# A change to a kernel

A Trainium2 kernel in raw Bass. Each change is traced through the code before it is run; then its result is given, and at the end why.

## The inputs

From the reference program:

~~~python
kernel_name = 'mk_lm_tower_d1_tok_ids2048_r4_72dcc9'
~~~

The reference program's inputs, by name, type and shape:

~~~text
x: int32 [32, 256]
L0_tok_weight: float32 [32000, 512]
L0_tok_extra: float32 [4, 512]
L0_attn_W_act: float32 [512, 1024]
L0_attn_W_val: float32 [512, 512]
L0_attn_W_rec: float32 [512, 1024]
L0_ffn_weight: float32 [512, 512]
L0_ffn_rram_variation: float32 [512, 512]
~~~

## The kernel

This version passes the check below. Parts that the changes do not touch are left out, as marked.

~~~python
from contextlib import ExitStack
import numpy as np
import concourse.bass as bass
from concourse import mybir
ALU = mybir.AluOpType
ACT = mybir.ActivationFunctionType
AX = mybir.AxisListType
F32 = mybir.dt.float32
F16 = mybir.dt.float16
I32 = mybir.dt.int32
P = 128
BATCH, SEQ, DIM, VOCAB, EXTRA = 32, 256, 512, 32000, 4
TOKENS = BATCH * SEQ
BLOCK = 512
NBLK = TOKENS // BLOCK
NSEQ = BLOCK // SEQ
TT = BLOCK // P
KT = DIM // P
PAIRS = KT // 2
SLOTS = 5
EPS = 1e-5
X_SCALE = 256.0
KV_SCALE = 2.0 ** 14
W_EXP = 12
EXP_MASK = 0x7F800000
TWO_PI = float(np.float32(2 * np.pi))
HALF_PI = float(np.float32(np.pi / 2))
PI_IN = 3.1415925
X_THRESHOLD, W_THRESHOLD, W_LEVEL = 0.33, 0.2, 0.6
D1, E, D3 = range(3)
ODD_FIRST = (1, 0, 3, 2)
def phase_steps():
    steps, total = np.zeros(SEQ, np.float32), 0.0
    for t in range(SEQ):
        want = ((t + 1) % 8) * np.pi / 4
        if want > np.pi:
            want -= 2 * np.pi
        steps[t] = np.float32(want - total)
        total += float(steps[t])
    return steps
def tower_kernel(nc, ids, table, w_act, w_val, w_rec, w_ffn, w_var, steps, out):
    with ExitStack() as ctx:
        def sb(name, shape, dt=F32):
            return ctx.enter_context(nc.sbuf_tensor(name, shape, dt))
        def sem(name):
            return ctx.enter_context(nc.semaphore(name))
        bank = [ctx.enter_context(nc.psum_tensor(f"bank{b}", [P, 512], F32)) for b in range(8)]
        step_row = sb("step_row", [P, SEQ])
        half = sb("half", [P, 2, TT])
        half_pi = sb("half_pi", [P, 1])
        rows = sb("rows", [P, TOKENS // P], I32)
        ones = sb("ones", [P, P])
        wact = [sb(f"wact_{n}", [P, 3, KT, DIM], F16) for n in ("hi", "lo")]
        wrec = [sb(f"wrec_{n}", [P, 3, KT, DIM], F16) for n in ("hi", "lo")]
        wval = [sb(f"wval_{n}", [P, KT, DIM], F16) for n in ("hi", "lo")]
        wffn = [sb(f"wffn_{n}", [P, KT, DIM], F16) for n in ("hi", "lo")]
        h = sb("h", [P, SLOTS, TT, DIM])
        xo = sb("xo", [P, NSEQ, DIM])
        xe = sb("xe", [P, NSEQ, DIM])
        xs = sb("xs", [P, NSEQ, DIM])
        x16 = [sb(f"x16_{n}", [P, 3, NSEQ, DIM], F16) for n in ("hi", "lo")]
        xT = [[sb(f"xT_{n}{b}", [P, 3, NSEQ, KT, P], F16) for n in ("hi", "lo")] for b in range(2)]
        chain = sb("chain", [P, 3, PAIRS, 2, BLOCK])
        z, ab, cd = [chain[:, n, :, :, :] for n in range(3)]
        kv = [sb(f"kv_{n}", [P, PAIRS, 2, BLOCK], F16) for n in ("hi", "lo")]
        r4 = sb("r4", [P, TT, DIM])
# ... lines 67 to 77 left out
        act_nat = chain[:, 0:2, :, :, :].rearrange("p n r c t -> p (n r c t)")
        act_sum = cd.rearrange("p r c t -> p (r c t)")
# ... lines 80 to 84 left out
        sign = wffn[1][:, :, :].rearrange("p k c -> p (k c)")
        def two_tap(nat):
            return nat.rearrange("p (k j c) -> p k j c", k=KT, j=2)
        d3_first = r4[:, 0:NSEQ, :]
        def by_k(flat):
            return flat.rearrange("p (k c) -> p k c", k=KT)
        ACT_W, REC_W, VAL_W, FFN_W = range(4)
        chunk_max = sb("chunk_max", [P, 2, KT])
        amax = sb("amax", [P, 4])
        amax_pos = sb("amax_pos", [P, 4])
        pow2 = sb("pow2", [P, 4])
        wscale = sb("wscale", [P, 4])
        unscale = sb("unscale", [P, 4])
        UNSCALE = [2.0 ** -W_EXP / X_SCALE] * 2 + [2.0 ** -W_EXP / KV_SCALE, 2.0 ** -W_EXP * 0.5]
        s_ids, s_ones, s_steps, s_woken = sem("s_ids"), sem("s_ones"), sem("s_steps"), sem("s_pow_woken")
        s_halfpi = sem("s_half_pi")
        s_const, s_zero, s_marked = sem("s_constants"), sem("s_shift_zeroed"), sem("s_banks_marked")
        s_wact = [sem(f"s_wact_loaded{k}") for k in range(KT)]
        s_wrec = [sem(f"s_wrec_loaded{k}") for k in range(KT)]
# ... lines 104 to 107 left out
        s_sc = [sem(f"s_scale_steps{w}") for w in range(4)]
        s_wsum, s_tap = [sem("s_act_sum"), sem("s_rec_sum")], sem("s_act_sum_pool")
        s_ve_even, s_rstd_even, s_nb_even = sem("s_ve_even"), sem("s_rstd_even"), sem("s_nbias_even")
        s_whi = [sem(f"s_w_hi{w}") for w in range(4)]
# ... lines 112 to 119 left out
        s_xo, s_xe, s_shift = sem("s_odd_rows"), sem("s_even_rows"), sem("s_shifted")
        s_d3, s_d1 = sem("s_d3"), sem("s_d1")
        s_hi = [sem(f"s_x_hi{n}") for n in range(3)]
        s_lo = [sem(f"s_x_lo{n}") for n in range(3)]
        s_xT = [[sem(f"s_xT{n}{a}") for a in range(2)] for n in range(3)]
# ... lines 125 to 141 left out
        LAST = NBLK - 1
        def has(j):
            return 0 <= j < NBLK
        @block.sync
        def _(sp):
            def load(nat, w, k, done):
                sp.dma_start(two_tap(nat)[:, k, :, :],
                             w.rearrange("(j k p) c -> k p j c", j=2, p=P)[k, :, :, :]).then_inc(done, 16)
            def shift(j):
                sp.wait_ge(s_xo, 2 * j + 2)
                if j > 0:
                    sp.wait_ge(s_d1, j)
                else:
                    sp.wait_ge(s_zero, 1)
                    sp.wait_ge(s_marked, 2)
                sp.dma_start(xs[1:113, :, :], xo[0:112, :, :]).then_inc(s_shift, 16)
                sp.dma_start(xs[113:128, :, :], xo[112:127, :, :]).then_inc(s_shift, 16)
            def x_transpose(j, kind, a):
                sp.wait_ge((s_hi, s_lo)[a][kind], j + 1)
                if j >= 2:
                    sp.wait_ge(s_rps, 4 * (j - 2) + 4)
                sp.dma_start_transpose(
                    xT[j % 2][a][:, kind, :, :, :].rearrange("p s k t -> p (s k) t"),
                    x16[a][:, kind, :, :].rearrange("p s c -> p (s c)")).then_inc(s_xT[kind][a], 16)
            def x_transposes(j):
                for kind in (E, D3, D1):
                    for a in range(2):
                        x_transpose(j, kind, a)
            def q_transpose(j, t):
                sp.wait_ge(s_q, 4 * j + t + 1)
                if j > 0:
                    sp.wait_ge(s_fps, 4 * (j - 1) + t + 1)
                sp.dma_start_transpose(qT[:, t, :, :], q[:, t, :]).then_inc(s_qT[t], 16)
            def store(j):
                sp.wait_ge(s_fin, 4 * j + 4)
                sp.dma_start(out_v[j, :, :, :],
                             h[:, j % SLOTS, :, :].rearrange("p (s e) d -> p s (e d)", e=2))\
                    .then_inc(s_out, 16)
            sp.dma_start(rows[:, :], ids[:, :]).then_inc(s_ids, 16)
            for k in range(KT):
                load(act_nat, w_act, k, s_wact[k])
            sp.dma_start(step_row[:, :], steps[:, :]).then_inc(s_steps, 16)
            x_transpose(0, E, 0)
            x_transpose(0, E, 1)
            shift(0)
            x_transpose(0, D3, 0)
            x_transpose(0, D3, 1)
            x_transpose(0, D1, 0)
            x_transpose(0, D1, 1)
            sp.dma_start(by_k(val_nat), w_val.rearrange("(k p) c -> p k c", p=P)).then_inc(s_wval, 16)
            for i in range(NBLK):
                if has(i + 1):
# ... lines 194 to 214 left out
        def _(pool):
            def gather(j):
                for t in (0, 2, 1, 3) if j == 0 else range(TT):
                    pool.indirect_dma_start(
                        h[:, j % SLOTS, t, :], None, table,
                        bass.IndirectOffsetOnAxis(ap=rows[:, TT * j + t:TT * j + t + 1], axis=0),
                    ).then_inc(s_first[t] if j == 0 else s_gath[j % SLOTS], 16)
            def inverse_std(j):
                pool.wait_ge(s_ve[0], j + 1)
                pool.wait_ge(s_xo, 2 * j)
                pool.wait_ge(s_xe, 2 * j)
                pool.tensor_tensor(rstd[:, :], ve[0][:, :], half[:, 0, :], ALU.pow).then_inc(s_rstd, 1)
            def plain_std(j):
                pool.wait_ge(s_ve[1], j + 1)
                pool.tensor_tensor(std[:, :], ve[1][:, :], half[:, 1, :], ALU.pow).then_inc(s_std, 1)
            pool.memset(xs[:, :, :], 0.0).then_inc(s_zero, 1)
            pool.memset(half[:, 0, :], -0.5).then_inc(s_const, 1)
            pool.memset(half[:, 1, :], 0.5).then_inc(s_const, 1)
            pool.wait_ge(s_const, 2)
            pool.tensor_tensor(std[:, :], half[:, 1, :], half[:, 1, :], ALU.pow).then_inc(s_woken, 1)
            pool.wait_ge(s_ids, 16)
            gather(0)
# ... lines 237 to 240 left out
            pool.wait_ge(s_ve_even, 1)
            pool.tensor_tensor(rstd[:, 0:TT:2], ve[0][:, 0:TT:2], half[:, 0, 0:TT:2], ALU.pow).then_inc(s_rstd_even, 1)
            pool.wait_ge(s_ve[0], 1)
            pool.tensor_tensor(rstd[:, 1:TT:2], ve[0][:, 1:TT:2], half[:, 0, 1:TT:2], ALU.pow).then_inc(s_rstd, 1)
            gather(1)
            for k in range(KT):
                pool.wait_ge(s_wrec[k], 16)
            pool.wait_ge(s_lo[D1], 1)
            pool.tensor_tensor(by_k(rec_sum), two_tap(rec_nat)[:, :, 0, :], two_tap(rec_nat)[:, :, 1, :],
                               ALU.add).then_inc(s_wsum[1], 1)
            inverse_std(1)
            for i in range(NBLK):
                if i == 0:
                    pool.wait_ge(s_wlo[REC_W], 3)
                    for a in range(2):
                        pool.wait_ge(s_xT[D1][a], 32)
                    pool.dma_start(by_k(ffn_nat), w_ffn.rearrange("(k p) c -> p k c", p=P)).then_inc(s_wffn, 16)
                    gather(2)
                    pool.wait_ge(s_wlo[VAL_W], 1)
                    pool.dma_start(by_k(var_nat), w_var.rearrange("(k p) c -> p k c", p=P)).then_inc(s_wvar, 16)
                    gather(3)
                if i == 2:
# ... lines 263 to 276 left out
        def _(pe):
            PARTS = ((0, 0), (0, 1), (1, 0))
            MOVING_LO_LAST = ((0, 0), (1, 0), (0, 1))
            WEIGHT_LO_FIRST_BLOCK = ((0, 0), (0, 1), (1, 0))
            FINISH = (WEIGHT_LO_FIRST_BLOCK[-1], MOVING_LO_LAST[-1])
            WEIGHT_LO_LAST = ((0, 0), (0, 1), (1, 0))
            def act_part(i, p, kind, e, a, b, two):
                c = 2 * p + two
                dst = bank[4 + 2 * p + e][:, two * SEQ:(two + 1) * SEQ]
                for k in range(KT):
                    ins = pe.matmul(dst.rearrange("p (s t) -> p s t", s=NSEQ),
                                    wact[a][:, kind, k, c * P:(c + 1) * P],
                                    xT[i % 2][b][:, kind, :, k, :],
                                    start=(kind == E and two == 0 and a == 0 and b == 0 and k == 0),
                                    stop=(kind != E and two == 1 and (a, b) == FINISH[i > 0] and k == KT - 1),
                                    skip_group_check=True)
                return ins
            def act_term(i, p, kind, e):
                for two in range(2):
                    for a, b in MOVING_LO_LAST:
                        if two == 0 and p == 0 and a == 0:
                            pe.wait_ge(s_xT[kind][b], 16 * (i + 1))
                        ins = act_part(i, p, kind, e, a, b, two)
                return ins
            def first_act_term(kind, e, n_hi, n_lo, done):
                for a, b in WEIGHT_LO_FIRST_BLOCK:
                    if a == 0:
                        pe.wait_ge(s_xT[kind][b], 16)
                        pe.wait_ge(s_whi[ACT_W], n_hi)
                    else:
                        pe.wait_ge(s_wlo[ACT_W], n_lo)
                    for p in range(PAIRS):
                        if kind == D3 and a == 0 and b == 0:
                            pe.wait_ge(s_acopy, p + 1)
                        act_part(0, p, kind, e, a, b, 0)
                        ins = act_part(0, p, kind, e, a, b, 1)
                        if a == 1:
                            ins.then_inc(done, 1)
            def bound(w):
                pe.wait_ge(s_amax[w], 1)
                pe.matmul(bank[w % 3][:, 0:1], ones[:, :], amax[:, w:w + 1], start=True, stop=True)\
                    .then_inc(s_bound[w], 1)
            def act_shared(i):
                for p in range(PAIRS):
                    pe.wait_ge(s_rsig, 4 * (i - 1) + 2 * p + 2)
                    act_term(i, p, E, 0).then_inc(s_ashare, 1)
            def act_rest(i, p):
                pe.wait_ge(s_acopy, 2 * i + p + 1)
                act_term(i, p, D3, 1).then_inc(s_aps, 1)
                if i == 2 and p == 1:
                    pe.wait_ge(s_t, 1)
                    bound(FFN_W)
                act_term(i, p, D1, 0).then_inc(s_aps, 1)
# ... lines 330 to 340 left out
            def rec_product(i):
                for s in range(NSEQ):
                    pe.wait_ge(s_z, 4 * i + 2 * s + 2)
                    rec_term(i, s, E, 0, 1).then_inc(s_rshare, 1)
                for s in range(NSEQ):
                    pe.wait_ge(s_rcopy, 2 * i + s + 1)
                    rec_term(i, s, D3, 1, 2).then_inc(s_rps, 1)
                    rec_term(i, s, D1, 0, 3).then_inc(s_rps, 1)
# ... lines 349 to 362 left out
            def ffn_product(j, t):
# ... lines 364 to 368 left out
                for k in range(KT):
                    for b in (0, 1):
                        ins = pe.matmul(bank[t + 4 * (j == LAST)][:, :], qT[:, t, k, :], wffn[b][:, k, :],
                                        start=(n == 0), stop=(n == 2 * KT - 1))
                        n += 1
                ins.then_inc(s_fps, 1)
            pe.wait_ge(s_zero, 1)
            for b in (5, 7):
                pe.matmul(bank[b][:, :], xs[:, 0, 0:P // 2].bitcast(F16), xs[:, 1, 0:DIM // 2].bitcast(F16),
                          start=True, stop=True).then_inc(s_marked, 1)
            pe.wait_ge(s_ones, 1)
            bound(ACT_W)
            first_act_term(E, 0, 2, 2, s_ashare)
            first_act_term(D3, 1, 4, 3, s_aps_odd)
            bound(REC_W)
            first_act_term(D1, 0, 5, 4, s_aps_even)
# ... lines 385 to 414 left out
        def _(act):
            def load(nat, w, k, done):
                act.dma_start(two_tap(nat)[:, k, :, :],
                              w.rearrange("(j k p) c -> k p j c", j=2, p=P)[k, :, :, :]).then_inc(done, 16)
            def weight_hi(w, dst, src):
                act.activation(dst, src, ACT.Identity, scale=wscale[:, w:w + 1]).then_inc(s_whi[w], 1)
            def norm(j, t, dst, done):
                act.activation(dst, h[:, j % SLOTS, t, :], ACT.Identity,
                               bias=nbias[:, t:t + 1], scale=rstd[:, t:t + 1]).then_inc(done, 1)
            def norm_odd(j):
                act.wait_ge(s_nb, j + 1)
                if j > 0:
                    act.wait_ge(s_lo[D3], j)
                for s in range(NSEQ):
                    norm(j, 2 * s + 1, xo[:, s, :], s_xo)
            def norm_even(j):
                if j > 0:
                    act.wait_ge(s_lo[D1], j)
                for s in range(NSEQ):
                    norm(j, 2 * s, xe[:, s, :], s_xe)
            def x_hi(j, kind):
                src, ready, count = {E: (xe, s_xe, 2 * j + 2), D3: (xo, s_d3, j + 1), D1: (xe, s_d1, j + 1)}[kind]
                if j == 0 and kind == D3:
                    src = d3_first
                act.wait_ge(ready, count)
                if j > 0:
                    act.wait_ge(s_xT[kind][0], 16 * j)
                act.activation(x16[0][:, kind, :, :], src[:, :, :], ACT.Copy).then_inc(s_hi[kind], 1)
            def act_copy(i, p):
                act.wait_ge(s_ashare, 2 * i + p + 1)
                if i == 0:
                    act.wait_ge(s_marked, p + 1)
                act.activation(bank[5 + 2 * p][:, :], bank[4 + 2 * p][:, :], ACT.Copy).then_inc(s_acopy, 1)
            def rec_copy(i, s):
                act.wait_ge(s_rshare, 2 * i + s + 1)
                act.activation(bank[5 + 2 * s][:, :], bank[4 + 2 * s][:, :], ACT.Copy).then_inc(s_rcopy, 1)
            def z_sigmoid(i, n):
                p, e = n // 2, 1 - n % 2
# ... lines 453 to 461 left out
            def squares(j):
                flat = r4[:, :, :]
                act.wait_ge(s_rsig, 4 * j + 4)
                act.activation(flat, flat, ACT.Square).then_inc(s_r2, 1)
                act.wait_ge(s_r2, j + 1)
                act.activation(flat, flat, ACT.Square).then_inc(s_r4, 1)
            def kv_hi(j):
                act.wait_ge(s_parts, 2 * j + 2)
                if j > 0:
                    act.wait_ge(s_vps, 4 * j)
                act.activation(kv[0].rearrange("p r c (m e q) -> p (r c m) e q", m=NSEQ, e=2),
                               z.rearrange("p r c (m q e) -> p (r c m) e q", m=NSEQ, e=2),
                               ACT.Copy).then_inc(s_kvhi, 2)
            def pair_kv_hi(j, r):
                act.wait_ge(s_parts, 2 * j + r + 1)
                if r == 0 and j > 0:
                    act.wait_ge(s_vps, 4 * j)
                act.activation(kv[0][:, r, :, :].rearrange("p c (m e q) -> p (c m) e q", m=NSEQ, e=2),
                               z[:, r, :, :].rearrange("p c (m q e) -> p (c m) e q", m=NSEQ, e=2),
                               ACT.Copy).then_inc(s_kvhi, 1)
            def last_squares(half):
                flat = r4[:, 2 * half:2 * half + 2, :]
                act.wait_ge(s_rsig, 4 * LAST + 2 * half + 2)
                act.activation(flat, flat, ACT.Square).then_inc(s_r2, 1)
                act.wait_ge(s_r2, LAST + half + 1)
                act.activation(flat, flat, ACT.Square).then_inc(s_r4, 1)
            def modulus_exp(i):
                act.wait_ge(s_mod, 4 * i + 4)
                act.activation(ab[:, :, 1, :], ab[:, :, 1, :], ACT.Exp, scale=0.5).then_inc(s_exp, 1)
            def z_square(i):
                act.wait_ge(s_zc, 2 * i + 2)
                act.activation(ab, z, ACT.Square).then_inc(s_sq, 1)
            def logarithms(i):
                act.preload_act_table_set("natural_log_exp_and_others")
                act.activation(cd, z, ACT.Ln).then_inc(s_lnz, 1)
                act.wait_ge(s_sum, i + 1)
                act.activation(ab[:, :, 0, :], ab[:, :, 0, :], ACT.Ln).then_inc(s_lns, 1)
            def tangent(i):
                act.wait_ge(s_diff, i + 1)
                act.activation(cd[:, :, 0, :], cd[:, :, 0, :], ACT.Tanh, scale=0.5).then_inc(s_tanh, 1)
            def arctangent(i):
                act.wait_ge(s_tanh, i + 1)
                act.activation(cd[:, :, 0, :], cd[:, :, 0, :], ACT.Arctan).then_inc(s_atan, 1)
            def sines(i):
                act.preload_act_table_set("trig_and_small")
                act.wait_ge(s_rest, i + 1)
                act.activation(cd[:, :, 1, :], cd[:, :, 0, :], ACT.Abs).then_inc(s_abs, 2)
                act.wait_ge(s_ang, i + 1)
                act.activation(z[:, :, 1, :], z[:, :, 1, :], ACT.Sin).then_inc(s_sin, 2)
                act.wait_ge(s_abs, 2 * i + 2)
                act.activation(z[:, :, 0, :], cd[:, :, 1, :], ACT.Sin, bias=half_pi[:, :], scale=-1.0)\
                    .then_inc(s_sin, 2)
                act.preload_act_table_set("sigmoid_and_others")
# ... lines 515 to 525 left out
            def rec_sigmoid(i, n):
                t = ODD_FIRST[n]
                if i > 0:
                    act.wait_ge(s_h1, 4 * (i - 1) + t + 1)
                act.wait_ge(s_rps, 4 * i + n + 1)
                act.activation(r4[:, t, :], bank[4 + t][:, :], ACT.Sigmoid,
                               scale=unscale[:, REC_W:REC_W + 1]).then_inc(s_rsig, 1)
            def half_k(ap, n):
                return ap[:, 2 * n:2 * n + 2, :]
            act.preload_act_table_set("sigmoid_and_others")
# ... lines 536 to 538 left out
            act.wait_ge(s_halfpi, 1)
            act.wait_ge(s_nb_even, 1)
            norm_even(0)
            x_hi(0, E)
            act.wait_ge(s_sc[ACT_W], 4)
            act.wait_ge(s_wsum[0], 1)
            act.wait_ge(s_tap, KT - 1)
            for n in range(2):
                weight_hi(ACT_W, half_k(wact[0][:, E, :, :], n), half_k(by_k(act_sum), n))
            norm_odd(0)
            weight_hi(ACT_W, half_k(wact[0][:, D3, :, :], 0), half_k(two_tap(act_nat)[:, :, 1, :], 0))
            x_hi(0, D3)
            weight_hi(ACT_W, half_k(wact[0][:, D3, :, :], 1), half_k(two_tap(act_nat)[:, :, 1, :], 1))
            x_hi(0, D1)
            act_copy(0, 0)
            act_copy(0, 1)
            weight_hi(ACT_W, wact[0][:, D1, :, :], two_tap(act_nat)[:, :, 0, :])
            act.wait_ge(s_sc[REC_W], 4)
            act.wait_ge(s_wsum[1], 1)
            weight_hi(REC_W, wrec[0][:, E, :, :], by_k(rec_sum))
            act.wait_ge(s_wlo[ACT_W], 4)
            z_sigmoid(0, 0)
            z_sigmoid(0, 1)
# ... lines 562 to 711 left out
        def _(dve):
            def scans(dst, done, data0, data1, initial, op0, op1):
                for p in range(PAIRS):
                    for s in range(NSEQ):
                        cols = slice(s * SEQ, (s + 1) * SEQ)
                        dve.tensor_tensor_scan(dst[:, p, 1, cols], data0[:, p, 0, cols],
                                               step_row[:, :] if data1 is None else data1[:, p, cols],
                                               initial, op0, op1).then_inc(done, 1)
            def largest(dst, src, done):
                dve.tensor_reduce(dst, src, AX.XY if len(src.shape) == 3 else AX.X, ALU.max,
                                  apply_absolute_value=True).then_inc(done, 1)
            def weight_scale(w):
                one = slice(w, w + 1)
                dve.wait_ge(s_bound[w], 1)
                dve.tensor_scalar(amax_pos[:, one], bank[w % 3][:, 0:1], 1e-30, None, ALU.max).then_inc(s_sc[w], 1)
                dve.wait_ge(s_sc[w], 1)
                dve.tensor_scalar(pow2[:, one].bitcast(I32), amax_pos[:, one].bitcast(I32), EXP_MASK, None,
                                  ALU.bitwise_and).then_inc(s_sc[w], 1)
                dve.wait_ge(s_sc[w], 2)
                dve.tensor_scalar(wscale[:, one].bitcast(I32), pow2[:, one].bitcast(I32), -1.0,
                                  float((2 * 127 + W_EXP) << 23), ALU.mult, ALU.add).then_inc(s_sc[w], 1)
                dve.tensor_scalar(unscale[:, one], pow2[:, one], UNSCALE[w], None, ALU.mult).then_inc(s_sc[w], 1)
            def weight_lo(w, n, lo, src, hi):
                dve.wait_ge(s_sc[w], 4)
                dve.wait_ge(s_whi[w], n + 1)
                dve.scalar_tensor_tensor(lo, src, wscale[:, w:w + 1], hi, ALU.mult, ALU.subtract)\
                    .then_inc(s_wlo[w], 1)
            def two_tap_lo(w, n, dst, nat, total):
                kind = (E, D3, D1)[n]
                src = {E: by_k(total), D3: two_tap(nat)[:, :, 1, :], D1: two_tap(nat)[:, :, 0, :]}[kind]
                weight_lo(w, n, dst[1][:, kind, :, :], src, dst[0][:, kind, :, :])
            def rec_chunk(k):
                dve.wait_ge(s_wrec[k], 16)
                largest(chunk_max[:, 1, k:k + 1], two_tap(rec_nat)[:, k, :, :], s_chunk[1])
            def norm_stats(j):
                dve.wait_ge(s_gath[j % SLOTS], 64 * (j // SLOTS + (j % SLOTS > 0)))
                for t in range(TT):
                    dve.bn_stats(stats[0][:, t, :], h[:, j % SLOTS, t, :]).then_inc(s_bn[0], 1)
                for t in range(TT):
                    dve.wait_ge(s_bn[0], 4 * j + t + 1)
                    dve.bn_aggr(mv[0][:, t, :], stats[0][:, t, :]).then_inc(s_mv[0], 1)
                dve.wait_ge(s_mv[0], 4 * j + 4)
                dve.tensor_scalar(ve[0][:, :], mv[0][:, :, 1], EPS, X_SCALE ** -2, ALU.add, ALU.mult)\
                    .then_inc(s_ve[0], 1)
            def norm_bias(j):
                dve.wait_ge(s_rstd, j + 1)
                if j > 0:
                    dve.wait_ge(s_xe, 2 * j)
                dve.scalar_tensor_tensor(nbias[:, :], mv[0][:, :, 0], -1.0, rstd[:, :], ALU.mult, ALU.mult)\
                    .then_inc(s_nb, 1)
            def x_lo(j, kind):
                src = (xo if j > 0 else d3_first) if kind == D3 else xe
                if kind == E:
                    dve.wait_ge(s_xe, 2 * j + 2)
                elif kind == D3:
                    dve.wait_ge(s_d3, j + 1)
                else:
                    dve.wait_ge(s_d1, j + 1)
                dve.wait_ge(s_hi[kind], j + 1)
                if j > 0:
                    dve.wait_ge(s_xT[kind][1], 16 * j)
                dve.tensor_tensor(x16[1][:, kind, :, :], src[:, :, :], x16[0][:, kind, :, :], ALU.subtract)\
                    .then_inc(s_lo[kind], 1)
            def odd_difference(j):
                dve.wait_ge(s_shift, 32 * (j + 1))
                dve.wait_ge(s_xe, 2 * j + 2)
                dve.tensor_tensor(xo[:, :, :], xo[:, :, :], xe[:, :, :], ALU.subtract).then_inc(s_d3, 1)
            def first_odd_difference():
                dve.wait_ge(s_xo, 2)
                dve.wait_ge(s_xe, 2)
                dve.tensor_tensor(d3_first, xo[:, :, :], xe[:, :, :], ALU.subtract).then_inc(s_d3, 1)
            def even_difference(j):
                dve.wait_ge(s_hi[E], j + 1)
                dve.wait_ge(s_shift, 32 * (j + 1))
                dve.tensor_tensor(xe[:, :, :], xs[:, :, :], xe[:, :, :], ALU.subtract).then_inc(s_d1, 1)
            def clamp_z(i, p):
                dve.wait_ge(s_z, 4 * i + 2 * p + 2)
                dve.tensor_scalar(z[:, p, :, :], z[:, p, :, :], 0.5, None, ALU.max).then_inc(s_zc, 1)
            def square_sum(i):
                dve.wait_ge(s_sq, i + 1)
                dve.tensor_tensor(ab[:, :, 0, :], ab[:, :, 0, :], ab[:, :, 1, :], ALU.add).then_inc(s_sum, 1)
            def log_ratio(i):
                dve.wait_ge(s_lnz, i + 1)
                dve.tensor_tensor(cd[:, :, 0, :], cd[:, :, 1, :], cd[:, :, 0, :], ALU.subtract).then_inc(s_diff, 1)
            def largest_scan(i):
                dve.wait_ge(s_lns, i + 1)
                scans(ab, s_max, ab, ab[:, :, 0, :], -1e30, ALU.max, ALU.max)
            def modulus_scan(i):
                dve.wait_ge(s_max, 4 * i + 4)
                scans(ab, s_mod, ab, ab[:, :, 1, :], 0.0, ALU.add, ALU.subtract)
            def turns(i):
                dve.wait_ge(s_atan, i + 1)
                scans(cd, s_turn, cd, None, 0.0, ALU.add, ALU.add)
            def reduce_angle(i):
                rest, total = cd[:, :, 0, :], cd[:, :, 1, :]
                whole = rest.bitcast(I32)
                dve.wait_ge(s_turn, 4 * i + 4)
                dve.tensor_scalar(whole, total, 1 / TWO_PI, None, ALU.mult).then_inc(s_whole, 1)
                dve.wait_ge(s_whole, i + 1)
                dve.scalar_tensor_tensor(rest, whole, -TWO_PI, total, ALU.mult, ALU.add).then_inc(s_rest, 1)
                dve.wait_ge(s_rest, i + 1)
                dve.tensor_scalar(z[:, :, 1, :], rest, PI_IN, -PI_IN, ALU.min, ALU.max).then_inc(s_ang, 1)
            def parts(i):
                dve.wait_ge(s_exp, i + 1)
                for p in range(PAIRS):
                    dve.wait_ge(s_sin, 4 * i + 2 * p + 2 if i == 0 else 4 * i + 4)
                    dve.scalar_tensor_tensor(z[:, p, :, :],
                                             ab[:, p, 1, :].unsqueeze(1).broadcast_to([P, 2, BLOCK]),
                                             KV_SCALE, z[:, p, :, :], ALU.mult, ALU.mult).then_inc(s_parts, 1)
            def kv_lo(j):
                dve.wait_ge(s_kvhi, 2 * j + 2)
                dve.tensor_tensor(kv[1].rearrange("p r c (m e q) -> p (r c m) e q", m=NSEQ, e=2),
                                  z.rearrange("p r c (m q e) -> p (r c m) e q", m=NSEQ, e=2),
                                  kv[0].rearrange("p r c (m e q) -> p (r c m) e q", m=NSEQ, e=2),
                                  ALU.subtract).then_inc(s_kvlo, 2)
            def pair_kv_lo(j, r):
                dve.wait_ge(s_kvhi, 2 * j + r + 1)
                dve.tensor_tensor(kv[1][:, r, :, :].rearrange("p c (m e q) -> p (c m) e q", m=NSEQ, e=2),
                                  z[:, r, :, :].rearrange("p c (m q e) -> p (c m) e q", m=NSEQ, e=2),
                                  kv[0][:, r, :, :].rearrange("p c (m e q) -> p (c m) e q", m=NSEQ, e=2),
                                  ALU.subtract).then_inc(s_kvlo, 1)
            def gate(j, t):
                dve.wait_ge(s_r4, j + 1 + (j == LAST and t >= 2))
                dve.wait_ge(s_vps, 4 * j + t + 1)
                dve.scalar_tensor_tensor(r4[:, t, :], r4[:, t, :], 0.0625, bank[t + 4 * (j == LAST)][:, :],
                                         ALU.max, ALU.mult)\
                    .then_inc(s_t, 1)
            def residual(j, t):
                rows_t = h[:, j % SLOTS, t, :]
                dve.wait_ge(s_t, 4 * j + t + 1)
                dve.scalar_tensor_tensor(rows_t, r4[:, t, :], unscale[:, VAL_W:VAL_W + 1], rows_t,
                                         ALU.mult, ALU.add).then_inc(s_h1, 1)
            def gates(j, pair):
                for t in (2 * pair, 2 * pair + 1):
                    gate(j, t)
                for t in (2 * pair, 2 * pair + 1):
                    residual(j, t)
            def h1_stats(j, t):
                dve.wait_ge(s_h1, 4 * j + t + 1)
                dve.bn_stats(stats[1][:, t, :], h[:, j % SLOTS, t, :]).then_inc(s_bn[1], 1)
            def h1_var(j):
                for t in range(TT):
                    dve.wait_ge(s_bn[1], 4 * j + t + 1)
                    dve.bn_aggr(mv[1][:, t, :], stats[1][:, t, :]).then_inc(s_mv[1], 1)
                dve.wait_ge(s_mv[1], 4 * j + 4)
                dve.tensor_scalar(ve[1][:, :], mv[1][:, :, 1], EPS, None, ALU.add).then_inc(s_ve[1], 1)
            def thresholds(j):
                dve.wait_ge(s_std, j + 1)
                dve.scalar_tensor_tensor(thr_lo[:, :], std[:, :], -X_THRESHOLD, mv[1][:, :, 0], ALU.mult, ALU.add)\
                    .then_inc(s_thr, 1)
                dve.scalar_tensor_tensor(thr_hi[:, :], std[:, :], X_THRESHOLD, mv[1][:, :, 0], ALU.mult, ALU.add)\
                    .then_inc(s_thr, 1)
            def below(j, t, ready):
                dve.wait_ge(s_thr, ready)
                if j > 0:
                    dve.wait_ge(s_qT[t], 16 * j)
                dve.tensor_scalar(q[:, t, :], h[:, j % SLOTS, t, :], thr_lo[:, t:t + 1], None, ALU.is_lt)\
                    .then_inc(s_below, 1)
            def ternary(j, t):
                dve.wait_ge(s_below, 4 * j + t + 1)
                dve.scalar_tensor_tensor(q[:, t, :], h[:, j % SLOTS, t, :], thr_hi[:, t:t + 1], q[:, t, :],
                                         ALU.is_gt, ALU.subtract).then_inc(s_q, 1)
            def ternaries(j):
                for t in range(TT):
                    below(j, t, 2 * j + 2)
                for t in range(TT):
                    ternary(j, t)
            def final(j, t):
                rows_t = h[:, j % SLOTS, t, :]
                dve.wait_ge(s_fps, 4 * j + t + 1)
                dve.scalar_tensor_tensor(rows_t, bank[t + 4 * (j == LAST)][:, :], unscale[:, FFN_W:FFN_W + 1], rows_t,
                                         ALU.mult, ALU.add).then_inc(s_fin, 1)
            dve.memset(half_pi[:, :], HALF_PI).then_inc(s_halfpi, 1)
            dve.memset(ones[:, :], 1.0).then_inc(s_ones, 1)
            def act_chunk(k):
                dve.wait_ge(s_wact[k], 16)
                largest(chunk_max[:, 0, k:k + 1], two_tap(act_nat)[:, k, :, :], s_chunk[0])
            def act_lo_half(n):
                k = slice(2 * n, 2 * n + 2)
                weight_lo(ACT_W, n, wact[1][:, E, k, :], by_k(act_sum)[:, k, :], wact[0][:, E, k, :])
            def first_stats(e, done):
                tiles = slice(e, TT, 2)
                for s in range(NSEQ):
                    dve.wait_ge(s_first[2 * s + e], 16)
                    dve.bn_stats(stats[0][:, 2 * s + e, :], h[:, 0, 2 * s + e, :]).then_inc(s_bn[0], 1)
                for s in range(NSEQ):
                    dve.wait_ge(s_bn[0], 2 * e + s + 1)
                    dve.bn_aggr(mv[0][:, 2 * s + e, :], stats[0][:, 2 * s + e, :]).then_inc(s_mv[0], 1)
                dve.wait_ge(s_mv[0], 2 * e + 2)
                dve.tensor_scalar(ve[0][:, tiles], mv[0][:, tiles, 1], EPS, X_SCALE ** -2, ALU.add, ALU.mult)\
                    .then_inc(done, 1)
            def first_bias(e, ready, done):
                tiles = slice(e, TT, 2)
                dve.wait_ge(ready, 1)
                dve.scalar_tensor_tensor(nbias[:, tiles], mv[0][:, tiles, 0], -1.0, rstd[:, tiles],
                                         ALU.mult, ALU.mult).then_inc(done, 1)
# ... lines 908 to 915 left out
            dve.tensor_tensor(by_k(act_sum)[:, KT - 1, :], two_tap(act_nat)[:, KT - 1, 0, :],
                              two_tap(act_nat)[:, KT - 1, 1, :], ALU.add).then_inc(s_wsum[0], 1)
            weight_scale(ACT_W)
            first_stats(1, s_ve[0])
            first_bias(1, s_rstd, s_nb)
            x_lo(0, E)
            act_lo_half(0)
            act_lo_half(1)
            first_odd_difference()
            rec_chunk(0)
            x_lo(0, D3)
            rec_chunk(1)
            even_difference(0)
            weight_lo(ACT_W, 3, wact[1][:, D3, :, :], two_tap(act_nat)[:, :, 1, :], wact[0][:, D3, :, :])
            x_lo(0, D1)
            rec_chunk(2)
            rec_chunk(3)
            dve.wait_ge(s_chunk[1], KT)
            largest(amax[:, REC_W:REC_W + 1], chunk_max[:, 1, :], s_amax[REC_W])
            weight_scale(REC_W)
# ... lines 936 to 1118 left out
def kernel(x, L0_tok_weight, L0_tok_extra, L0_attn_W_act, L0_attn_W_val, L0_attn_W_rec, L0_ffn_weight,
# ... lines 1120 to 1122 left out
    def by_c_tile(w, axis):
        w = np.moveaxis(np.asarray(w), axis, 0)
        w = w.reshape(PAIRS, P, 2, -1).transpose(0, 2, 1, 3).reshape(DIM, -1)
        return np.moveaxis(w, 0, axis)
# ... lines 1127 to 1137 left out
    args = [nc.dram_tensor(name, a.shape, mybir.dt.from_np(a.dtype), kind="ExternalInput").ap()
            for name, a in arrays.items()]
    out = nc.dram_tensor("out", (BATCH, SEQ, DIM), F32, kind="ExternalOutput").ap()
# ... lines 1141 to 1144 left out
~~~

## The check

Each version is built for the chip and then run in the instruction-level simulator with its race detector on. The run must end, and the outputs must be finite and agree with the reference within bounds. A version can fail by a data race, a semaphore race, a deadlock, NaN or inf, wrong values, a read of memory that it has not written, or a refusal by the build. The simulator fills memory that was never written with NaN and refuses most reads of bytes that still belong to an earlier tile.

## Change 1, to the kernel above

~~~diff
--- before.py
+++ after.py
@@ -50,6 +50,7 @@
         half_pi = sb("half_pi", [P, 1])
         rows = sb("rows", [P, TOKENS // P], I32)
         ones = sb("ones", [P, P])
+        ident = sb("ident", [P, P])
         wact = [sb(f"wact_{n}", [P, 3, KT, DIM], F16) for n in ("hi", "lo")]
         wrec = [sb(f"wrec_{n}", [P, 3, KT, DIM], F16) for n in ("hi", "lo")]
         wval = [sb(f"wval_{n}", [P, KT, DIM], F16) for n in ("hi", "lo")]
@@ -85,10 +86,15 @@
         sign = wffn[1][:, :, :].rearrange("p k c -> p (k c)")
         def two_tap(nat):
             return nat.rearrange("p (k j c) -> p k j c", k=KT, j=2)
-        d3_first = r4[:, 0:NSEQ, :]
+        even_T = kv[0][:, :, :, :].rearrange("p r c t -> p (r c t)").bitcast(F32)
+        def first_T(s):
+            return even_T[:, s * DIM:(s + 1) * DIM]
+        def tokens_last(flat):
+            return flat.rearrange("p (k t) -> p k t", k=KT)
         def by_k(flat):
             return flat.rearrange("p (k c) -> p k c", k=KT)
         ACT_W, REC_W, VAL_W, FFN_W = range(4)
+        BOUND_BANK = (2, 1, 2, 0)
         chunk_max = sb("chunk_max", [P, 2, KT])
         amax = sb("amax", [P, 4])
         amax_pos = sb("amax_pos", [P, 4])
@@ -97,6 +103,10 @@
         unscale = sb("unscale", [P, 4])
         UNSCALE = [2.0 ** -W_EXP / X_SCALE] * 2 + [2.0 ** -W_EXP / KV_SCALE, 2.0 ** -W_EXP * 0.5]
         s_ids, s_ones, s_steps, s_woken = sem("s_ids"), sem("s_ones"), sem("s_steps"), sem("s_pow_woken")
+        s_ident, s_Teven, s_Todd, s_evenT = sem("s_ident"), sem("s_even_turned"), sem("s_odd_turned"), sem("s_even_kept")
+        s_fd3, s_fd1 = sem("s_first_d3"), sem("s_first_d1")
+        s_fhi = [sem(f"s_first_hi{n}") for n in range(3)]
+        s_flo = [sem(f"s_first_lo{n}") for n in range(3)]
         s_halfpi = sem("s_half_pi")
         s_const, s_zero, s_marked = sem("s_constants"), sem("s_shift_zeroed"), sem("s_banks_marked")
         s_wact = [sem(f"s_wact_loaded{k}") for k in range(KT)]
@@ -149,15 +159,15 @@
                              w.rearrange("(j k p) c -> k p j c", j=2, p=P)[k, :, :, :]).then_inc(done, 16)
             def shift(j):
                 sp.wait_ge(s_xo, 2 * j + 2)
-                if j > 0:
-                    sp.wait_ge(s_d1, j)
+                if j > 1:
+                    sp.wait_ge(s_d1, j - 1)
                 else:
                     sp.wait_ge(s_zero, 1)
                     sp.wait_ge(s_marked, 2)
                 sp.dma_start(xs[1:113, :, :], xo[0:112, :, :]).then_inc(s_shift, 16)
                 sp.dma_start(xs[113:128, :, :], xo[112:127, :, :]).then_inc(s_shift, 16)
             def x_transpose(j, kind, a):
-                sp.wait_ge((s_hi, s_lo)[a][kind], j + 1)
+                sp.wait_ge((s_hi, s_lo)[a][kind], j)
                 if j >= 2:
                     sp.wait_ge(s_rps, 4 * (j - 2) + 4)
                 sp.dma_start_transpose(
@@ -180,14 +190,8 @@
             sp.dma_start(rows[:, :], ids[:, :]).then_inc(s_ids, 16)
             for k in range(KT):
                 load(act_nat, w_act, k, s_wact[k])
+            sp.wait_ge(s_flo[D1], NSEQ)
             sp.dma_start(step_row[:, :], steps[:, :]).then_inc(s_steps, 16)
-            x_transpose(0, E, 0)
-            x_transpose(0, E, 1)
-            shift(0)
-            x_transpose(0, D3, 0)
-            x_transpose(0, D3, 1)
-            x_transpose(0, D1, 0)
-            x_transpose(0, D1, 1)
             sp.dma_start(by_k(val_nat), w_val.rearrange("(k p) c -> p k c", p=P)).then_inc(s_wval, 16)
             for i in range(NBLK):
                 if has(i + 1):
@@ -227,7 +231,9 @@
             def plain_std(j):
                 pool.wait_ge(s_ve[1], j + 1)
                 pool.tensor_tensor(std[:, :], ve[1][:, :], half[:, 1, :], ALU.pow).then_inc(s_std, 1)
-            pool.memset(xs[:, :, :], 0.0).then_inc(s_zero, 1)
+            pool.wait_ge(s_ones, 1)
+            pool.affine_select(ident[:, :], ones[:, :], pattern=[[-1, P]], compare_op=ALU.is_equal, fill=0.0,
+                               base=0, channel_multiplier=1).then_inc(s_ident, 1)
             pool.memset(half[:, 0, :], -0.5).then_inc(s_const, 1)
             pool.memset(half[:, 1, :], 0.5).then_inc(s_const, 1)
             pool.wait_ge(s_const, 2)
@@ -245,7 +251,7 @@
             gather(1)
             for k in range(KT):
                 pool.wait_ge(s_wrec[k], 16)
-            pool.wait_ge(s_lo[D1], 1)
+            pool.wait_ge(s_flo[D1], NSEQ)
             pool.tensor_tensor(by_k(rec_sum), two_tap(rec_nat)[:, :, 0, :], two_tap(rec_nat)[:, :, 1, :],
                                ALU.add).then_inc(s_wsum[1], 1)
             inverse_std(1)
@@ -253,7 +259,7 @@
                 if i == 0:
                     pool.wait_ge(s_wlo[REC_W], 3)
                     for a in range(2):
-                        pool.wait_ge(s_xT[D1][a], 32)
+                        pool.wait_ge(s_xT[D1][a], 16)
                     pool.dma_start(by_k(ffn_nat), w_ffn.rearrange("(k p) c -> p k c", p=P)).then_inc(s_wffn, 16)
                     gather(2)
                     pool.wait_ge(s_wlo[VAL_W], 1)
@@ -280,10 +286,10 @@
             WEIGHT_LO_FIRST_BLOCK = ((0, 0), (0, 1), (1, 0))
             FINISH = (WEIGHT_LO_FIRST_BLOCK[-1], MOVING_LO_LAST[-1])
             WEIGHT_LO_LAST = ((0, 0), (0, 1), (1, 0))
-            def act_part(i, p, kind, e, a, b, two):
+            def act_part(i, p, kind, e, a, b, two, ks=range(KT)):
                 c = 2 * p + two
                 dst = bank[4 + 2 * p + e][:, two * SEQ:(two + 1) * SEQ]
-                for k in range(KT):
+                for k in ks:
                     ins = pe.matmul(dst.rearrange("p (s t) -> p s t", s=NSEQ),
                                     wact[a][:, kind, k, c * P:(c + 1) * P],
                                     xT[i % 2][b][:, kind, :, k, :],
@@ -295,13 +301,25 @@
                 for two in range(2):
                     for a, b in MOVING_LO_LAST:
                         if two == 0 and p == 0 and a == 0:
-                            pe.wait_ge(s_xT[kind][b], 16 * (i + 1))
+                            pe.wait_ge(s_xT[kind][b], 16 * i)
                         ins = act_part(i, p, kind, e, a, b, two)
                 return ins
+            def turn(src, s, dst, done):
+                for k in range(KT):
+                    ins = pe.matmul(dst[:, k * P:(k + 1) * P], src[:, s, k * P:(k + 1) * P], ident[:, :],
+                                    start=True, stop=True, is_transpose=True)
+                ins.then_inc(done, 1)
+            def first_even_high():
+                pe.wait_ge(s_fhi[E], NSEQ)
+                for half in range(2):
+                    pe.wait_ge(s_whi[ACT_W], half + 1)
+                    for p in range(PAIRS):
+                        for two in range(2):
+                            act_part(0, p, E, 0, 0, 0, two, (2 * half, 2 * half + 1))
             def first_act_term(kind, e, n_hi, n_lo, done):
-                for a, b in WEIGHT_LO_FIRST_BLOCK:
+                for a, b in WEIGHT_LO_FIRST_BLOCK[kind == E:]:
                     if a == 0:
-                        pe.wait_ge(s_xT[kind][b], 16)
+                        pe.wait_ge((s_fhi, s_flo)[b][kind], NSEQ)
                         pe.wait_ge(s_whi[ACT_W], n_hi)
                     else:
                         pe.wait_ge(s_wlo[ACT_W], n_lo)
@@ -314,7 +332,7 @@
                             ins.then_inc(done, 1)
             def bound(w):
                 pe.wait_ge(s_amax[w], 1)
-                pe.matmul(bank[w % 3][:, 0:1], ones[:, :], amax[:, w:w + 1], start=True, stop=True)\
+                pe.matmul(bank[BOUND_BANK[w]][:, 0:1], ones[:, :], amax[:, w:w + 1], start=True, stop=True)\
                     .then_inc(s_bound[w], 1)
             def act_shared(i):
                 for p in range(PAIRS):
@@ -378,6 +396,15 @@
                           start=True, stop=True).then_inc(s_marked, 1)
             pe.wait_ge(s_ones, 1)
             bound(ACT_W)
+            pe.wait_ge(s_ident, 1)
+            for s in range(NSEQ):
+                pe.wait_ge(s_xe, s + 1)
+                turn(xe, s, bank[s], s_Teven)
+            first_even_high()
+            pe.wait_ge(s_sc[ACT_W], 1)
+            for s in range(NSEQ):
+                pe.wait_ge(s_xo, s + 1)
+                turn(xo, s, bank[2 + s], s_Todd)
             first_act_term(E, 0, 2, 2, s_ashare)
             first_act_term(D3, 1, 4, 3, s_aps_odd)
             bound(REC_W)
@@ -423,23 +450,33 @@
                                bias=nbias[:, t:t + 1], scale=rstd[:, t:t + 1]).then_inc(done, 1)
             def norm_odd(j):
                 act.wait_ge(s_nb, j + 1)
-                if j > 0:
-                    act.wait_ge(s_lo[D3], j)
+                if j == 1:
+                    act.wait_ge(s_Todd, NSEQ)
+                if j > 1:
+                    act.wait_ge(s_lo[D3], j - 1)
                 for s in range(NSEQ):
                     norm(j, 2 * s + 1, xo[:, s, :], s_xo)
             def norm_even(j):
-                if j > 0:
-                    act.wait_ge(s_lo[D1], j)
+                if j == 1:
+                    act.wait_ge(s_Teven, NSEQ)
+                if j > 1:
+                    act.wait_ge(s_lo[D1], j - 1)
                 for s in range(NSEQ):
                     norm(j, 2 * s, xe[:, s, :], s_xe)
             def x_hi(j, kind):
-                src, ready, count = {E: (xe, s_xe, 2 * j + 2), D3: (xo, s_d3, j + 1), D1: (xe, s_d1, j + 1)}[kind]
-                if j == 0 and kind == D3:
-                    src = d3_first
+                src, ready, count = {E: (xe, s_xe, 2 * j + 2), D3: (xo, s_d3, j), D1: (xe, s_d1, j)}[kind]
                 act.wait_ge(ready, count)
-                if j > 0:
-                    act.wait_ge(s_xT[kind][0], 16 * j)
+                if j > 1:
+                    act.wait_ge(s_xT[kind][0], 16 * (j - 1))
                 act.activation(x16[0][:, kind, :, :], src[:, :, :], ACT.Copy).then_inc(s_hi[kind], 1)
+            def first_hi(kind, s):
+                src, ready = {E: (bank[s], s_Teven), D3: (r4[:, s, :], s_fd3), D1: (r4[:, 2 + s, :], s_fd1)}[kind]
+                act.wait_ge(ready, s + 1)
+                if kind == D1:
+                    act.wait_ge(s_fd1, NSEQ + 1)
+                act.activation(xT[0][0][:, kind, s, :, :], tokens_last(src[:, :]), ACT.Copy).then_inc(s_fhi[kind], 1)
+            def keep_even(s):
+                act.activation(first_T(s), bank[s][:, :], ACT.Copy).then_inc(s_evenT, 1)
             def act_copy(i, p):
                 act.wait_ge(s_ashare, 2 * i + p + 1)
                 if i == 0:
@@ -539,19 +576,24 @@
             act.wait_ge(s_halfpi, 1)
             act.wait_ge(s_nb_even, 1)
             norm_even(0)
-            x_hi(0, E)
             act.wait_ge(s_sc[ACT_W], 4)
             act.wait_ge(s_wsum[0], 1)
             act.wait_ge(s_tap, KT - 1)
+            weight_hi(ACT_W, half_k(wact[0][:, E, :, :], 0), half_k(by_k(act_sum), 0))
+            for s in range(NSEQ):
+                first_hi(E, s)
+            weight_hi(ACT_W, half_k(wact[0][:, E, :, :], 1), half_k(by_k(act_sum), 1))
+            norm_odd(0)
+            for s in range(NSEQ):
+                keep_even(s)
             for n in range(2):
-                weight_hi(ACT_W, half_k(wact[0][:, E, :, :], n), half_k(by_k(act_sum), n))
-            norm_odd(0)
-            weight_hi(ACT_W, half_k(wact[0][:, D3, :, :], 0), half_k(two_tap(act_nat)[:, :, 1, :], 0))
-            x_hi(0, D3)
-            weight_hi(ACT_W, half_k(wact[0][:, D3, :, :], 1), half_k(two_tap(act_nat)[:, :, 1, :], 1))
-            x_hi(0, D1)
+                weight_hi(ACT_W, half_k(wact[0][:, D3, :, :], n), half_k(two_tap(act_nat)[:, :, 1, :], n))
+            for s in range(NSEQ):
+                first_hi(D3, s)
             act_copy(0, 0)
             act_copy(0, 1)
+            for s in range(NSEQ):
+                first_hi(D1, s)
             weight_hi(ACT_W, wact[0][:, D1, :, :], two_tap(act_nat)[:, :, 0, :])
             act.wait_ge(s_sc[REC_W], 4)
             act.wait_ge(s_wsum[1], 1)
@@ -723,7 +765,7 @@
             def weight_scale(w):
                 one = slice(w, w + 1)
                 dve.wait_ge(s_bound[w], 1)
-                dve.tensor_scalar(amax_pos[:, one], bank[w % 3][:, 0:1], 1e-30, None, ALU.max).then_inc(s_sc[w], 1)
+                dve.tensor_scalar(amax_pos[:, one], bank[BOUND_BANK[w]][:, 0:1], 1e-30, None, ALU.max).then_inc(s_sc[w], 1)
                 dve.wait_ge(s_sc[w], 1)
                 dve.tensor_scalar(pow2[:, one].bitcast(I32), amax_pos[:, one].bitcast(I32), EXP_MASK, None,
                                   ALU.bitwise_and).then_inc(s_sc[w], 1)
@@ -760,29 +802,45 @@
                 dve.scalar_tensor_tensor(nbias[:, :], mv[0][:, :, 0], -1.0, rstd[:, :], ALU.mult, ALU.mult)\
                     .then_inc(s_nb, 1)
             def x_lo(j, kind):
-                src = (xo if j > 0 else d3_first) if kind == D3 else xe
+                src = xo if kind == D3 else xe
                 if kind == E:
                     dve.wait_ge(s_xe, 2 * j + 2)
                 elif kind == D3:
-                    dve.wait_ge(s_d3, j + 1)
+                    dve.wait_ge(s_d3, j)
                 else:
-                    dve.wait_ge(s_d1, j + 1)
-                dve.wait_ge(s_hi[kind], j + 1)
-                if j > 0:
-                    dve.wait_ge(s_xT[kind][1], 16 * j)
+                    dve.wait_ge(s_d1, j)
+                dve.wait_ge(s_hi[kind], j)
+                if j > 1:
+                    dve.wait_ge(s_xT[kind][1], 16 * (j - 1))
                 dve.tensor_tensor(x16[1][:, kind, :, :], src[:, :, :], x16[0][:, kind, :, :], ALU.subtract)\
                     .then_inc(s_lo[kind], 1)
             def odd_difference(j):
-                dve.wait_ge(s_shift, 32 * (j + 1))
+                dve.wait_ge(s_shift, 32 * j)
                 dve.wait_ge(s_xe, 2 * j + 2)
                 dve.tensor_tensor(xo[:, :, :], xo[:, :, :], xe[:, :, :], ALU.subtract).then_inc(s_d3, 1)
-            def first_odd_difference():
-                dve.wait_ge(s_xo, 2)
-                dve.wait_ge(s_xe, 2)
-                dve.tensor_tensor(d3_first, xo[:, :, :], xe[:, :, :], ALU.subtract).then_inc(s_d3, 1)
+            def first_lo(kind, s):
+                src = {E: bank[s], D3: r4[:, s, :], D1: r4[:, 2 + s, :]}[kind]
+                dve.wait_ge(s_fhi[kind], s + 1)
+                if kind == D3:
+                    dve.wait_ge(s_fd3, s + 1)
+                if kind == D1:
+                    dve.wait_ge(s_fd1, NSEQ + 1)
+                dve.tensor_tensor(xT[0][1][:, kind, s, :, :], tokens_last(src[:, :]), xT[0][0][:, kind, s, :, :],
+                                  ALU.subtract).then_inc(s_flo[kind], 1)
+            def first_odd_difference(s):
+                dve.wait_ge(s_Todd, s + 1)
+                dve.wait_ge(s_evenT, s + 1)
+                dve.tensor_tensor(r4[:, s, :], bank[2 + s][:, :], first_T(s), ALU.subtract).then_inc(s_fd3, 1)
+            def first_even_difference(s):
+                dve.tensor_tensor(tokens_last(r4[:, 2 + s, :])[:, :, 1:P], tokens_last(bank[2 + s][:, :])[:, :, 0:P - 1],
+                                  tokens_last(first_T(s))[:, :, 1:P], ALU.subtract).then_inc(s_fd1, 1)
+            def first_even_edge():
+                dve.tensor_scalar(r4[:, 2:4, :].rearrange("p s (k t) -> p (s k) t", k=KT)[:, :, 0:1],
+                                  even_T.rearrange("p (g t) -> p g t", g=NSEQ * KT)[:, :, 0:1], -1.0, None,
+                                  ALU.mult).then_inc(s_fd1, 1)
             def even_difference(j):
-                dve.wait_ge(s_hi[E], j + 1)
-                dve.wait_ge(s_shift, 32 * (j + 1))
+                dve.wait_ge(s_hi[E], j)
+                dve.wait_ge(s_shift, 32 * j)
                 dve.tensor_tensor(xe[:, :, :], xs[:, :, :], xe[:, :, :], ALU.subtract).then_inc(s_d1, 1)
             def clamp_z(i, p):
                 dve.wait_ge(s_z, 4 * i + 2 * p + 2)
@@ -883,6 +941,7 @@
                                          ALU.mult, ALU.add).then_inc(s_fin, 1)
             dve.memset(half_pi[:, :], HALF_PI).then_inc(s_halfpi, 1)
             dve.memset(ones[:, :], 1.0).then_inc(s_ones, 1)
+            dve.memset(xs[:, :, :], 0.0).then_inc(s_zero, 1)
             def act_chunk(k):
                 dve.wait_ge(s_wact[k], 16)
                 largest(chunk_max[:, 0, k:k + 1], two_tap(act_nat)[:, k, :, :], s_chunk[0])
@@ -918,18 +977,22 @@
             weight_scale(ACT_W)
             first_stats(1, s_ve[0])
             first_bias(1, s_rstd, s_nb)
-            x_lo(0, E)
+            for s in range(NSEQ):
+                first_lo(E, s)
             act_lo_half(0)
             act_lo_half(1)
-            first_odd_difference()
-            rec_chunk(0)
-            x_lo(0, D3)
-            rec_chunk(1)
-            even_difference(0)
+            for s in range(NSEQ):
+                first_odd_difference(s)
+            for s in range(NSEQ):
+                first_even_difference(s)
+            first_even_edge()
+            for s in range(NSEQ):
+                first_lo(D3, s)
             weight_lo(ACT_W, 3, wact[1][:, D3, :, :], two_tap(act_nat)[:, :, 1, :], wact[0][:, D3, :, :])
-            x_lo(0, D1)
-            rec_chunk(2)
-            rec_chunk(3)
+            for s in range(NSEQ):
+                first_lo(D1, s)
+            for k in range(KT):
+                rec_chunk(k)
             dve.wait_ge(s_chunk[1], KT)
             largest(amax[:, REC_W:REC_W + 1], chunk_max[:, 1, :], s_amax[REC_W])
             weight_scale(REC_W)
~~~

### Trace

1. The diff in order.
- Names: `ident` [P,P] f32; `even_T` over `kv[0]`; `BOUND_BANK` = (2,1,2,0); semaphores s_ident, s_Teven, s_Todd, s_evenT, s_fd3, s_fd1, s_fhi, s_flo.
- SP: `shift` and `x_transpose` counts drop by one; the block-0 shift and six transposes go; the `step_row` load waits for s_flo[D1].
- Pool: `affine_select` into `ident`; the `xs` memset leaves; two waits change.
- PE: `turn` into banks 0-3, `first_even_high`, `ks` in `act_part`, new waits.
- ACT: `first_hi`, `keep_even`, shifted counts, new start order.
- DVE: `first_lo`, first differences into r4, the edge column, the `xs` memset, shifted counts.

2. Shapes of the aliases. `kv[0]` is 2·2·512 = 2048 f16 = 4096 B per partition, so 1024 f32 = 2 × 512: `first_T(0)` is 0:512 and `first_T(1)` is 512:1024. Its next visible writer is `kv_hi(0)` or a pair form, behind s_parts, which DVE raises long after the edge op whose increment s_fd1 = 3 was waited for. `ident` adds 512 B per partition; the total cannot be formed with declarations left out.

3. Does the turn give the layout of the removed DMA transpose? Out is `lhsT.T @ ident`, so `bank[s][d, k*128+t]` = x[t, s, k*128+d]. The old target view was `p (s k) t`, the same element at (s,k,t), and `tokens_last` splits k then t. Input, identity and output are fp32, as a transpose needs. Four `start=True` transposes per bank clear bits, not data; the Trainium skill's PSUM page says four packed transposes are fine. `affine_select` tests p − i = 0, which keeps ones on the diagonal; s_ones precedes it and s_ident precedes the PE read.

4. Do the differences keep sign and shift? Old D3 was xo − xe, and the new one is bank[2+s] − first_T(s). Old D1 was xo[t−1] − xe[t], with zero in place of xo at t = 0. New columns 1:128 take odd 0:127 minus even 1:128, and column 0 of all 8 groups gets even × −1.0. Values agree. Each DVE op has one PSUM input at most, which the hardware requires.

5. Accumulation in banks 4 and 6. `first_even_high` half 0: p=0, two=0, k=0 carries start; two=1 finds clear bits and overwrites. Half 1 runs k=2,3 without start and adds. `first_act_term(E)` then skips (0,0) through `[True:]` and runs (0,1), (1,0). Every product appears once, and s_ashare rises at (1,0) for p=0 and 1.

6. Renumbered counts. Block 0 no longer raises s_hi, s_lo, s_xT, s_d3, s_d1 or s_shift. Block 1: `x_transpose` waits s_hi ≥ 1, `odd_difference` s_shift ≥ 32, `x_hi(1,D3)` s_d3 ≥ 1, `act_term` 16. Block 2: `shift` waits s_d1 ≥ 1, x16 reuse waits s_xT ≥ 16, xo reuse waits s_lo[D3] ≥ 1; all name block 1. Block 15: 15, 480, 240, again its own completion. Pool's D1 wait falls from 32 to 16 and still names block 1's transpose. The two buffers xT[0], xT[1] alternate; block 2's DMA into xT[0] waits s_rps ≥ 4, after block 0's products.

7. Block 1 overwriting xo and xe: who last read them in block 0? Only `turn`. `norm_odd(1)` waits s_Todd ≥ 2 and `norm_even(1)` s_Teven ≥ 2. The first `shift(1)` needs zeroed xs and the PE marking read done: s_zero ≥ 1 and s_marked ≥ 2 remain, with s_zero now raised by DVE.

8. Does the new startup order deadlock? PE: bound(ACT), turn even, high products, turn odd, E low, D3, bound(REC), D1. ACT: even norm, half weight, first_hi(E), half weight, norm_odd after s_nb, keep_even, D3 weights, first_hi(D3), act_copy, first_hi(D1). DVE raises s_nb before `first_lo(E)`, then the act lows, differences, D3 low, D1 low, rec chunks. act_copy needs E low, which needs s_wlo = 2 from DVE with no later ACT op. `first_lo(D1)` needs first_hi(D1), after act_copy. REC's amax comes afterwards and PE reaches its wait with E and D3 done. No cycle appears.

9. Bank reuse. Bank 2 holds the ACT bound: s_sc ≥ 1 precedes the odd turn. Bank 1 takes the REC bound after s_amax[REC_W]; DVE had by then waited s_evenT ≥ 2 and finished `first_lo(E,1)`. VAL in bank 2 and FFN in bank 0 come later.

10. Can ACT and DVE read bank 0 together? `keep_even(0)` reads `bank[s]` with no s_flo[E] wait, and `first_lo(E,0)` reads the same bank after s_fhi[E] ≥ 1. The skill's PSUM page says even two reads from different engines on one bank collide on the chip. Nothing orders this pair. Both leave from s_nb: ACT first does two 512-wide norms, roughly 0.7 µs each, while DVE does two 512-wide reads of about that length, bank 0 first. So DVE's bank 0 read should normally be over before `keep_even(0)`, and its bank 1 read near done before `keep_even(1)`. No bytes change in either read, so no data value depends on the order. Whether the check counts a read beside a read is not stated.

11. Same-engine reads after writes on DVE: `first_lo(D3)` waits s_fd3; `first_lo(D1)` waits s_fd1 ≥ 3, which covers both differences and the edge. `first_hi(D1)` has the same wait, and each first_lo follows its ACT read through s_fhi.

12. Left out: z_sigmoid, rec_term, val_product and the aliases of rec_nat, rec_sum, val_nat; they are not guessed at. The gates before rec_sum and the val load were moved to s_flo[D1], the equivalent point.

13. Weighing: counts, layout and values hold. The riskiest new access is `keep_even` on banks 0-1 beside `first_lo(E)`; its write side is closed by s_Teven in first_hi, and reuse by s_evenT, leaving only a read against a read. A pass is the likelier forecast, with a bank conflict as the main alternative.

Verdict before the run: it passes the check (chance of passing: 62 in 100).

### Result

The version failed with a data race.

~~~text
PsumBankConflict: PSUM bank conflict (core 0): Activation READ(bank0) and the earlier DVE READ(bank0) both use PSUM bank 0, partitions 0-31, and nothing orders them: the earlier instruction is DVE instruction #26 and engine Activation is only synchronized with DVE instructions through #25.
Prior Instruction I-7422 : DVE TensorTensor wait:S[s_first_hi1]>=1 out=[dt.float16@xT_lo0_set+1024:[[3072, 128], [1, 512]]] in=[dt.float32@bank0_set:[[512, 128], [1, 512]], dt.float16@xT_hi0_set+1024:[[3072, 128], [1, 512]]] op=AluOpType.subtract  update:S[s_first_lo1]++1
Current Instruction I-6188 : ACT Activation out=[dt.float32@kv_hi_set:[[1024, 128], [1, 512]]] in=[dt.float32@bank0_set:[[512, 128], [1, 512]], 0, 1, 0] func=ActivationFunctionType.Copy  update:S[s_even_kept]++1
~~~

## Trying a fix

Step 10 found this pair. DVE instruction #26 is `first_lo(E, 0)`, raising `s_first_lo1`; the Activation READ raising `s_even_kept` is `keep_even(0)`. Synchronization reaches only #25. `keep_even(s)` must wait for `s_flo[E]` ≥ s + 1, which also mends the same slip on bank 1.

~~~diff
--- before.py
+++ after.py
@@ -477,4 +477,5 @@
                 act.activation(xT[0][0][:, kind, s, :, :], tokens_last(src[:, :]), ACT.Copy).then_inc(s_fhi[kind], 1)
             def keep_even(s):
+                act.wait_ge(s_flo[E], s + 1)
                 act.activation(first_T(s), bank[s][:, :], ACT.Copy).then_inc(s_evenT, 1)
             def act_copy(i, p):
~~~

Each `keep_even(s)` now follows the DVE read of its bank. No cycle forms: `first_lo(E, s)` needs only `s_fhi[E]` and earlier DVE work, all supplied before ACT reaches `keep_even`. DVE raises each count in order, so the count of 1 or 2 names its own read. Banks 2 and 3 have no ACT reader in the printed startup. The main risk is a second fault in left-out aliases or waits, hidden until now; a pass is likelier. Chance of passing: 77 in 100.

The patched version passed the check.

The run confirms that one wait in `keep_even` clears the reported conflict and that no deadlock follows in the check; the patched version was not run on a chip. The patch cures the fault: it orders the two readers. It gives up only the overlap of each copy with DVE's subtraction on the same bank. A wait on `s_evenT` ≥ s + 1 ahead of the bank reads in `first_lo(E, s)` would be another place (not run). Bank 1 was not tested alone.

## Why change 1 failed

The deciding rule comes from the check's own report and from the Trainium skill's PSUM page: two engines reading one bank and quadrant need an order between them. Before the change, `x_hi(0, E)` and `x_lo(0, E)` both read `xe` in SBUF, so no bank was shared.

By that page an overlap on a chip raises `PSUM_COLLISION` and mostly returns wrong data to the readers, so the values read on a chip could be wrong whenever the two reads overlap (not run).

The trace in hindsight. Step 10 quoted the bank rule and then let its finding go. It leaned on an estimated lead of two norms, "roughly 0.7 µs each", and on "No bytes change in either read, so no data value depends on the order". The check asks whether anything orders the accesses, and a likely time gap orders nothing. Colliding readers mostly get wrong data by the same PSUM page, so the claim about data values is false for the chip.

The step had recorded "no s_flo[E] wait" and "Nothing orders this pair". Those findings are true and, with the bank rule, were enough to forecast the conflict.

Step 13 repeated the error with "leaving only a read against a read". Its "reuse by s_evenT" orders later DVE work after the copy, not the copy after `first_lo`; step 9 likewise closes bank 1 only for the later REC bound. Step 8's finding of no cycle does not bear on this pair.

To carry over. When a change adds a second engine's access to a PSUM bank, read or write, look for a semaphore wait, direct or through a chain of waits, that orders it against every other engine's access to that bank and quadrant, reads included; an estimated time gap does not replace one.
